# A change to a kernel

A Trainium2 kernel in raw Bass. Each change is traced through the code before it is run; then its result is given, and at the end why.

## The inputs

From the reference program:

~~~python
kernel_name = 'mk_adaln_attn_ffn_d1_seqx_r8_0cfcb1'
~~~

The reference program's inputs, by name, type and shape:

~~~text
x: float32 [8, 128, 128]
cond_1024: float32 [8, 128]
L0_cond_Wx: float32 [128, 128]
L0_cond_Wh: float32 [128, 128]
L0_cond_b: float32 [128]
L0_attn_latent_w: float32 [128, 36]
L0_attn_latent_b: float32 [36]
L0_attn_Wd_w: float32 [16, 128, 36]
L0_attn_Wd_b: float32 [16, 36]
L0_attn_out_w: float32 [576, 128]
L0_attn_out_b: float32 [128]
L0_cond2_conv_b: float32 [128]
L0_cond2_Wp: float32 [128, 128]
L0_cond2_bp: float32 [128]
L0_cond2_Ws: float32 [128, 64]
L0_cond2_bs: float32 [64]
L0_cond2_A_log: float32 [64]
L0_cond2_dt_log: float32 [64]
L0_cond2_Wo: float32 [64, 128]
L0_cond2_bo: float32 [128]
L0_ffn_Wqkv: float32 [6, 128, 3072]
L0_ffn_q_scale: float32 [6, 64]
L0_ffn_k_scale: float32 [6, 64]
L0_ffn_Wo: float32 [6, 1024, 128]
L0_ffn_ln_g: float32 [6, 128]
L0_ffn_ln_b: float32 [6, 128]
L0_ffn_W1: float32 [6, 128, 682]
L0_ffn_b1: float32 [6, 682]
L0_ffn_W2: float32 [6, 341, 128]
L0_ffn_b2: float32 [6, 128]
~~~

## The kernel

This version passes the check below. Parts that the changes do not touch are left out, as marked.

~~~python
from contextlib import ExitStack
import concourse.bass as bass
import numpy as np
from concourse import mybir
ALU = mybir.AluOpType
ACT = mybir.ActivationFunctionType
AX_X = mybir.AxisListType.X
F32 = mybir.dt.float32
BF16 = mybir.dt.bfloat16
F32R = mybir.dt.float32r
I32 = mybir.dt.int32
P = 128
# ... lines 13 to 35 left out
UPPER = -4096
# ... lines 37 to 40 left out
Q_TERMS = 7
# ... lines 42 to 67 left out
def parts_of(c, mask):
    c = np.float32(c)
    upper = (c.view(np.int32) & np.int32(mask)).view(np.float32)
    return float(upper), float(c - upper)
def heads_of(tile, n, d=FD):
    return tile.rearrange("p (h d) -> p h d", d=d)
def program(nc, A, out):
    ctx = ExitStack()
    with ctx:
        def sb(name, shape, dt=F32):
            return ctx.enter_context(nc.sbuf_tensor(name, shape, dt))
        def sem(name):
            return ctx.enter_context(nc.semaphore(name))
# ... lines 81 to 160 left out
        xmb = sb("xmb", [P, 2, D])
        stats = sb("stats", [P, 2, 6])
        mv = sb("mv", [P, 2])
        rstd = sb("rstd", [P, 2])
        xn = sb("xn", [P, D])
        xnT = sb("xnT", [D, T])
        gate_in = sb("gate_in", [P, FI])
        gate_g = sb("gate_g", [P, FI])
        hg = sb("hg", [P, FI])
        hgT = sb("hgT", [P, 3, T])
        o_fin = sb("o_fin", [P, NB, D])
        w_part = sb("w_part", [P, 2, 2, D], F32R)
        part = sb("part", [P, 2, NB])
        own_at = [0, 0]
        def own(which, *shape):
            size, at = int(np.prod(shape)), own_at[which]
            own_at[which] = at + size
            flat = bank[:, OWN_BANKS[which], at:at + size]
            if len(shape) == 1:
                return flat
            names = "abc"[:len(shape)]
            return flat.rearrange("p (%s) -> p %s" % (" ".join(names), " ".join(names)),
                                  **dict(zip(names[1:], shape[1:])))
        pre = own(0, NB)
        offset = sb("offset", [P, 2])
        offset16 = sb("offset16", [1, 2 * D + BANK], BF16)
        signs = sb("signs", [P, 2])
        f_keep = own(0, NB, 3, 4)
        f_add = sb("f_add", [P, NB, 3, 4])
        f_guess = own(0, NB, 3, 4)
        c_upper = sb("c_upper", [P, NB, 3, 3])
        f_part = sb("f_part", [P, 9 * NB, 2])
        z_upper = sb("z_upper", [P, NB])
        z_part = own(0, NB, 2)
        in_sq = sq[:].rearrange("p a n -> p (a n)")
        rest_seq = in_sq[:, 0:54 * NB].rearrange("p (n k) -> p n k", k=6)
        fix_keep = own(1, NB, 3, 10)
        fix_add = in_sq[:, 84 * NB:114 * NB].rearrange("p (n a k) -> p n a k", a=3, k=10)
        fix_trace = sb("fix_trace", [P, NB, 3, 10])
        q_keep = own(1, NB, Q_TERMS)
        q_seq = sb("q_seq", [P, NB, Q_TERMS])
        q_trace = own(0, NB, Q_TERMS)
        h_own = q_trace[:, :, Q_TERMS - 1]
        h_now = sb("h_now", [P, NB])
        den_upper = sb("den_upper", [P, NB])
        den_part = own(1, NB, 2)
        quot_part = sb("quot_part", [P, NB, 2])
        clamped, rc, q0, nq, small_x = (own(0, NB) for _ in range(5))
        q_tmp = sb("q_tmp", [P, 4, NB])
        diag = [tile[:] for tile in diag_tiles]
        tri = [tile[:] for tile in (qT, kT)]
        guess_x = b1[:].rearrange("p a n -> p (a n)")[:, 0:NB * (D + 1)].rearrange("p (n k) -> p n k", k=D + 1)
        x_part = [tile[:].rearrange("p b c -> p (b c)").rearrange("p (t n) -> p t n", n=NB) for tile in (X, X1)]
        w_tmp = qk[:, 0:2, 0:D]
        minus_eye = qk[:, 2, 0:P]
        adds = qkv_w[:, 1, :].rearrange("p (n i c) -> p n i c", n=NB, c=3)
        bias_at = adds[:, :, D - 1, 2]
        chain = qkv_w[:, 1, :].rearrange("p (n i) -> p n i", n=NB)
        guess_h = qkv_w[:, 0, 0:NB * D].rearrange("p (n k) -> p n k", n=NB)
        def bank_rows(which):
            return bank[:, which, :].rearrange("p (n k) -> p n k", k=D)
        minus_h = [bank_rows(which) for which in MINUS_BANKS_H]
        links_h = [bank[:, first:first + 3, :].rearrange("p c (n k) -> p n k c", k=D) for first in REST_BANKS_H]
        ring = nc.dram_tensor('diag_ring', (RING, P, 2, NB, D), F32, kind='Internal').ap()
        in_x = sem("in_x")
        in_rnn = sem("in_rnn")
        in_att = sem("in_att")
        in_gate = sem("in_gate")
        in_const = sem("in_const")
        in_w = sem("in_w")
        stored = sem("stored")
        pool_up = sem("pool_up")
        ones_ready = sem("ones_ready")
        xT_pe = sem("xT_pe")
        xT_sb = sem("xT_sb")
        cond_pe = sem("cond_pe")
        cond_ready = sem("cond_ready")
        bp_pe = sem("bp_pe")
        bpc_ready = sem("bpc_ready")
        rnn_const = sem("rnn_const")
# ... lines 241 to 246 stand in the diff
        minus_placed = [sem("minus_placed_h%d" % half) for half in range(2)]
        diag_upper_h = sem("diag_upper_h")
        diag_lower_h = [sem("diag_lower_h%d" % half) for half in range(2)]
        diag_x_ready = [sem("diag_x%d" % half) for half in range(2)]
        zeros_ready = sem("zeros_ready")
        diag_x_sent = sem("diag_x_sent")
        ring_clear = sem("ring_clear")
        tri_h_first = sem("tri_h_first")
        tri_h_second = sem("tri_h_second")
        tri_x = sem("tri_x")
        x_scanned = sem("x_scanned")
        less_guess = sem("less_guess_x")
        less_guess_h = sem("less_guess_h")
        tri_h_mid = sem("tri_h_mid")
        banks_begun = sem("banks_begun")
        sum_ready = [sem("sum_h"), sem("sum_x")]
        h_made = sem("h_made")
        h_static = sem("h_static")
        own_const = sem("own_const")
        guessed = sem("guessed_x")
        diff_ready = sem("diff_h")
        rest_ready = [sem("rest_h"), sem("rest_x")]
        rest_placed_x = sem("rest_placed_x")
        sum_placed_x = sem("sum_placed_x")
        x_folded = sem("x_folded")
        h_folded = sem("h_folded")
        a_q = sem("a_q")
        a_qT = sem("a_qT")
        a_kv = sem("a_kv")
        a_kvT = sem("a_kvT")
        a_kn = sem("a_kn")
        a_kna = sem("a_kna")
        a_s = sem("a_s")
        a_mx = sem("a_mx")
        a_sub = sem("a_sub")
        a_exp = sem("a_exp")
        a_pT = sem("a_pT")
        a_pTe = sem("a_pTe")
        a_pv = sem("a_pv")
        a_den = sem("a_den")
        a_rd = sem("a_rd")
        a_norm = sem("a_norm")
        a_zTe = sem("a_zTe")
        a_o = sem("a_o")
        a_x1 = sem("a_x1")
        a_kept = sem("a_kept")
        a_x1T = sem("a_x1T")
        a_x1Te = sem("a_x1Te")
        g_proj = sem("g_proj")
        g_pre = sem("g_pre")
        g_v = sem("g_v")
        g_a = sem("g_a")
        g_out = sem("g_out")
        g_y = sem("g_y")
        warm_ready = sem("warm_ready")
        xs_ready = sem("xs_ready")
        xT_ready = sem("xT_ready")
        xsT_ready = sem("xsT_ready")
        qkv_ready = sem("qkv_ready")
        sq_ready = sem("sq_ready")
        rot_ready = sem("rot_ready")
        ss_ready = sem("ss_ready")
        rot_sum = sem("rot_sum")
        rs_ready = sem("rs_ready")
        ln_link = sem("ln_link")
        qk_ready = sem("qk_ready")
        v_ready = sem("v_ready")
        qkT_ready = [sem("qT_ready"), sem("kT_ready")]
        qkT_copied = [sem("qT_copied"), sem("kT_copied")]
        s_ready = sem("s_ready")
        s_max = sem("s_max")
        s_less = sem("s_less")
        s_sub = sem("s_sub")
        s_exp = [sem("s_exp%d" % n) for n in range(2)]
        s_den = sem("s_den")
        s_rden = [sem("s_rden%d" % n) for n in range(2)]
        p_ready = sem("p_ready")
        pT_ready = [sem("pT_ready%d" % n) for n in range(2)]
        pT_copied = [sem("pT_copied%d" % n) for n in range(2)]
        attT_ready = [sem("attT_ready%d" % n) for n in range(2)]
# ... lines 327 to 466 left out
            for layer in range(2, DEPTH):
                sp.wait_ge(in_w, LAYER_LOADS * layer)
                sp.wait_ge(x_ready, NB * layer)
                load_layer(layer, layer % 2)
            sp.wait_ge(fin_ready, 1)
            sp.dma_start(out.rearrange("b t c -> t b c"), o_fin[:]).then_inc(stored, 16)
            sp.wait_ge(stored, 16)
        @block.gpsimd
        def _(pool):
            for tile in (f_add[:], rest_seq, fix_add):
                pool.memset(tile, 0.0)
            pool.memset(xT[:, T:T + 2, :], 0.0)
            pool.memset(offset[:, 0:1], -OFFSET)
            pool.memset(offset[:, 1:2], OFFSET)
            pool.memset(offset16[:, 0:D], 1.0)
            pool.memset(offset16[:, D:2 * D], -1.0)
            pool.memset(offset16[:, 2 * D:], OFFSET)
            pool.memset(signs[:, 0:1], 1.0)
            pool.memset(signs[:, 1:2], -1.0).then_inc(rnn_const, 1)
            pool.wait_ge(rnn_const, 1)
            for block_, series in enumerate(BLOCKS):
                if block_ != 1:
                    pool.memset(f_add[:, :, block_, 0:1], series[0])
                for r in range(3):
                    c = series[r + 1]
                    c_up, c_low = parts_of(c, -(1 << CLEAR[block_][r]))
                    pool.memset(f_add[:, :, block_, r + 1:r + 2], c)
                    pool.memset(c_upper[:, :, block_, r:r + 1], c_up)
                    pool.memset(rest_seq[:, 3 * block_ + r::9, 3:4], c_low)
            pool.memset(guess_x[:, :, 0:1], OFFSET).then_inc(rnn_const, 1)
            pool.memset(wd[:], 0.0)
            pool.memset(latw[:], 0.0)
            pool.memset(wdb[:], 0.0)
            pool.memset(latb[:], 0.0)
            pool.memset(outw[:], 0.0)
            pool.memset(kv[:], 0.0).then_inc(pool_up, 1)
            pool.wait_ge(in_const, IN_CONST)
            pool.tensor_copy(masks[:], masks32[:])
            pool.wait_ge(in_x, 64)
            pool.tensor_copy(eye16[:], eye[:])
            pool.memset(halfs[:], -0.5)
            pool.memset(eps[:], 1e-5)
            pool.memset(x1T[:], 0.0)
            pool.memset(xsT[:], 0.0)
            pool.memset(decay[:], 1.0).then_inc(pool_up, 1)
            pool.wait_ge(pool_up, 2)
            pool.memset(decay[:, :, 0:1], 0.0)
            for layer in range(DEPTH):
                for n in range(2):
                    pool.tensor_tensor(rope_l[:, layer, 2 * n:2 * n + 2, :], rope[:, 2 * n:2 * n + 2, :],
                                       qk_scale[:, n, layer, :].unsqueeze(1).to_broadcast([P, 2, FD]), ALU.mult)
            pool.wait_ge(cond_ready, 1)
            for k in range(NB):
                pool.tensor_scalar(conv_w[:, k, :], wp[:], condT[:, k:k + 1], None, ALU.mult)
            def triangle(n, src, half, done):
                rows = slice(4 * half, 4 * half + 4)
                pool.tensor_tensor(tri[n][:, rows, :], upto[:].unsqueeze(1).to_broadcast([P, 4, D]),
                                   src[:, rows].unsqueeze(2).to_broadcast([P, 4, D]), ALU.mult).then_inc(done, 1)
            def place_sums_x(half, count):
                rows = slice(4 * half, 4 * half + 4)
                src = guess_x[:, rows, 1:]
                pool.wait_ge(guessed, count)
                pool.tensor_tensor(adds[:, rows, :, 1], src,
                                   offset[:, 0:1].unsqueeze(2).to_broadcast([P, 4, D]), ALU.add)
                pool.tensor_scalar(adds[:, rows, 0:D - 1, 2], src[:, :, 0:D - 1], -1.0, OFFSET, ALU.mult, ALU.add).then_inc(
                    sum_placed_x, 1)
            def diagonal(n, d, half, values, done):
                rows = slice(4 * half, 4 * half + 4)
                pool.tensor_tensor(diag[n][:, d, rows, :], eye[:].unsqueeze(1).to_broadcast([P, 4, D]),
                                   values.unsqueeze(2).to_broadcast([P, 4, D]), ALU.mult).then_inc(done, 1)
            def at_step(m):
                return xT[:, bass.ds(m, 1), :].rearrange("p a n -> p (a n)")
            pool.wait_ge(in_x, 64)
            pool.tensor_scalar(minus_eye, eye[:], -1.0, None, ALU.mult).then_inc(rnn_const, 1)
            pool.wait_ge(xT_sb, 2)
            for half in range(2):
                triangle(1, xT[:, 0, :], half, tri_x)
            place_sums_x(0, 1)
            place_sums_x(1, 2)
            with pool.Fori(0, T) as t:
# ... lines 547 to 553 stand in the diff
                diagonal(0, 0, 1, part[:, 0, 4:8], diag_upper_h)
                pool.tensor_copy(hT[:, :, bass.ds(value(pool, t + HT_AT), 1)].rearrange("p n a -> p (n a)"), h_now[:]).then_inc(h_ready, 1)
                later = at_step(this)
                for half in range(2):
                    pool.wait_ge(sum_ready[1], counts[half])
                    triangle(1, later, half, tri_x)
                pool.wait_ge(x_scanned, this)
                place_sums_x(0, counts[2])
                place_sums_x(1, counts[3])
            pool.wait_ge(h_static, T + 1)
            pool.tensor_copy(hT[:, :, T + HT_AT], h_now[:]).then_inc(h_ready, 1)
            pool.wait_ge(in_att, IN_ATT)
            pool.wait_ge(xT_pe, 2)
            pool.tensor_tensor(x_tok[:], x_tok[:], outb[:].unsqueeze(1).to_broadcast([P, NB, D]),
                               ALU.add).then_inc(pool_up, 1)
            def keep(i, par, new, mid, old, ahead):
                if mid:
                    pool.wait_ge(a_x1, value(pool, i))
                    pool.tensor_copy(one(X1, value(pool, i - 1)), x1s[:, 1 - par, :]).then_inc(a_kept, 1)
            slots(pool, NB, 3, keep)
            def slot(i, par, new, score, mid, old, ahead):
                def link(ins, semaphore, count):
                    ins.then_inc(semaphore, 1)
                    pool.wait_ge(semaphore, count)
                i = value(pool, i)
                def rotated(c):
                    pool.wait_ge(rot_ready, four + (c + 1))
                    if score:
                        pool.wait_ge(qkT_ready[c % 2], value(pool, 2 * i + (c // 2 - 1)))
                    o, c_, s_ = (r.rearrange("p (h s d) -> p h s d", s=2, d=HALF)
                                 for r in (qk[:, c, :], rot_c[:, c % 2, :], rot_s[:, c % 2, :]))
                    pool.tensor_tensor(o, c_, s_[:, :, ::-1, :], ALU.add).then_inc(rot_sum, 1)
                def unit_length(c):
                    eight = value(pool, 8 * i)
                    heads_summed = value(pool, four + (c + 1))
                    pool.wait_ge(pool_up, 1)
                    pool.wait_ge(ss_ready, heads_summed)
                    link(pool.tensor_scalar(rs[:, c, :], ss[:, c, :], 1e-24, None, ALU.max), rs_ready, eight + (2 * c + 1))
                    link(pool.tensor_tensor(rs[:, c, :], rs[:, c, :], halfs[:, 0:8], ALU.pow),
                         rs_ready, eight + (2 * c + 2))
                def scaled(c):
                    pool.wait_ge(rot_sum, four + (c + 1))
                    pool.tensor_tensor(heads_of(qk[:, c, :], 8), heads_of(qk[:, c, :], 8),
                                       rs[:, c, :].unsqueeze(2).to_broadcast([P, 8, FD]),
                                       ALU.mult).then_inc(qk_ready, 1)
                def deviation():
                    pool.wait_ge(var_ready, i - 1)
                    link(pool.tensor_tensor(rstd[:, 0:1], mv[:, 1:2], eps[:], ALU.add), ln_link, i - 1)
                    pool.tensor_tensor(rstd[:, 1:2], rstd[:, 0:1], halfs[:, 0:1], ALU.pow).then_inc(rstd_ready, 1)
                def add_bias():
                    half = place(pool, i - 2)[2]
                    pool.tensor_tensor(xmb[:, par, :], xm[:, par, :], one(b2, half), ALU.add).then_inc(xmb_ready, 1)
                if new:
                    four = value(pool, 4 * i)
                if new:
                    rotated(0)
                    unit_length(0)
                    scaled(0)
                    rotated(1)
                    unit_length(1)
                    scaled(1)
                    rotated(2)
                    unit_length(2)
                    scaled(2)
                if mid:
                    deviation()
                if new:
                    rotated(3)
                    unit_length(3)
                    scaled(3)
                if mid:
                    add_bias()
            slots(pool, UNITS, 4, slot)
        @block.scalar
        def _(act):
            act.wait_ge(xT_pe, 2)
            act.copy(xT[:, 0:T, 4:8].rearrange("c t b -> c b t"), heads_of(bank[:, 1, :], 4, T)).then_inc(xT_sb, 1)
            act.wait_ge(bp_pe, 1)
            act.activation(bpc[:], bank[:, 3, 0:1], ACT.Identity, bias=bp[:], scale=1.0).then_inc(bpc_ready, 1)
            def lower_h(first):
                for n in (first, first + 1):
                    ins = act.activation(diag[0][:, 1, n, :], eye[:], ACT.Copy, scale=part[:, 1, n:n + 1])
                ins.then_inc(diag_lower_h[1], 1)
            def triangle_mid():
                for n in (2, 3):
                    ins = act.activation(tri[0][:, n, :], upto[:], ACT.Copy, scale=h_now[:, n:n + 1])
# ... lines 640 to 667 left out
            with act.Fori(0, T) as t:
                this, two = value(act, t + 1), value(act, 2 * t)
                counts = [value(act, two + n) for n in (1, 2, 3, 4)]
                act.wait_ge(h_static, this)
# ... lines 672 to 674 left out
                act.wait_ge(split_h, this)
# ... lines 676 to 679 left out
                act.wait_ge(diff_ready, this)
                act.wait_ge(x_folded, this)
                place_minus_h(0)
                lower_h(6)
                act.wait_ge(x_scanned, this)
# ... lines 685 to 689 left out
                act.wait_ge(x_scanned, this)
# ... lines 691 to 806 left out
                    square(1)
                if mid:
                    probs(0)
                    probs(1)
                if score:
                    turned(2)
                if old:
                    normed()
                table(ACT.Gelu, 1)
                if score:
                    turned(3)
                if new:
                    square(2)
                if mid:
                    probs(2)
                if new:
                    square(3)
                if mid:
                    probs(3)
                if old:
                    gelu()
                table(ACT.Exp, 2)
                if score:
                    exp_of_rows()
                if mid:
                    attended(1)
                if ahead:
                    bring(i + 1, 1 - par)
                if mid:
                    attended(0)
                if new:
                    values(0)
                if old:
                    hidden()
                if ahead:
                    shifted(i + 1, 1 - par)
                if score:
                    exp_of_heads()
                if new:
                    values(1)
            bring(0, 0)
            shifted(0, 0)
            act.copy(warm[:], eye[:, 0:2]).then_inc(warm_ready, 1)
            act.wait_ge(warm_ready, 1)
            slots(act, UNITS, 4, slot)
        @block.vector
        def _(dve):
            dve.memset(ones_row[:], 1.0).then_inc(ones_ready, 1)
            dve.memset(o_fin[:], 0.0).then_inc(zeros_ready, 1)
            dve.wait_ge(xT_pe, 1)
            dve.tensor_copy(xT[:, 0:T, 0:4].rearrange("c t b -> c b t"), heads_of(bank[:, 0, :], 4, T)).then_inc(xT_sb, 1)
            dve.wait_ge(cond_pe, 1)
            dve.tensor_copy(condT[:], bank[:, 2, 0:NB]).then_inc(cond_ready, 1)
            dve.wait_ge(cond_ready, 1)
            dve.tensor_copy(h_own, condT[:]).then_inc(h_made, 1)
            dve.memset(f_keep, 0.0)
            dve.memset(fix_keep, 0.0)
            dve.memset(q_keep, 0.0).then_inc(own_const, 1)
            dve.wait_ge(own_const, 1)
            dve.memset(f_keep[:, :, 1, 0:1], 1.0)
            dve.memset(fix_keep[:, :, 1, 0:1], 1.0)
            for link in (2, 3):
                dve.memset(fix_keep[:, :, :, link:10:3], 1.0)
            dve.memset(q_keep[:, :, 1:Q_TERMS - 1], 1.0).then_inc(own_const, 1)
            dve.wait_ge(own_const, 2)
            count = [0]
            def step(ins):
                count[0] += 1
                ins.then_inc(rnn_op, 1)
                return count[0]
            def after(n):
                dve.wait_ge(rnn_op, n)
            def upper(dst, src):
                return step(dve.tensor_scalar(dst.bitcast(I32), src.bitcast(I32), UPPER, None, ALU.bitwise_and))
            def tt(dst, a, b, op):
                return step(dve.tensor_tensor(dst, a, b, op))
            def open_step(this):
                dve.wait_ge(h_made, this)
                if not isinstance(this, int):
                    dve.wait_ge(h_ready, value(dve, this - 1))
# ... lines 887 to 895 stand in the diff
                dve.wait_ge(guess_copied, count)
                dve.tensor_scalar(dst[:, :, 0:1], guess_h[:, rows, 0:1], -1.0, None, ALU.mult)
                dve.tensor_tensor(dst[:, :, 1:], bank_rows(GUESS_BANKS_H[half])[:, :, 0:D - 1], guess_h[:, rows, 1:],
                                  ALU.subtract).then_inc(diff_ready, 1)
            def fold_x(half):
                rows = slice(4 * half, 4 * half + 4)
                return dve.tensor_reduce(minus_h[half][:, :, D - 1], chain[:, rows, :], AX_X, ALU.add)
            def fold_h(half):
                return dve.tensor_reduce(pre[:, 4 * half:4 * half + 4], links_h[half], mybir.AxisListType.XY, ALU.add)
            def placed_x(halves):
                dve.wait_ge(rest_placed_x, halves)
                dve.wait_ge(sum_placed_x, halves)
            def products(dst, a, b):
                return tt(dst, a.unsqueeze(3).to_broadcast([P, a.shape[1], 2, 2]),
                          b.unsqueeze(2).to_broadcast([P, a.shape[1], 2, 2]), ALU.mult)
            def tanh():
                xc, big, q0_big, xt = (q_tmp[:, n, :] for n in range(4))
                cells = [P, NB, 3, 3]
                n_x = step(dve.tensor_scalar(clamped, pre, TANH_CLAMP, -TANH_CLAMP, ALU.min, ALU.max))
                n_x = step(dve.tensor_scalar(xc, pre, TANH_CLAMP, -TANH_CLAMP, ALU.min, ALU.max))
                after(n_x)
                one_, other = (a.unsqueeze(2).unsqueeze(3).to_broadcast(cells) for a in (clamped, xc))
                n_z = tt(f_keep[:, :, :, 1:4], one_, other, ALU.mult)
                n_w = tt(fix_keep[:, :, :, 1:10:3], one_, other, ALU.mult)
                after(n_z)
                z = f_keep[:, :, 0, 1]
                n_f = step(dve.tensor_tensor_scan(
                    f_guess.rearrange("p n a k -> p (n a k)"), f_keep.rearrange("p n a k -> p (n a k)"),
                    f_add[:].rearrange("p n a k -> p (n a k)"), 0.0, ALU.mult, ALU.add))
                n_b = step(dve.tensor_scalar(big, z, SMALL_SQ, None, ALU.is_ge))
                n_u = upper(z_upper[:], z)
                upper(z_part[:, :, 0], z)
                after(n_b)
                n_s = step(dve.scalar_tensor_tensor(out=small_x, in0=big, scalar=0.0, in1=pre, op0=ALU.is_equal,
                                                    op1=ALU.mult))
                after(n_u)
                n_v = tt(z_part[:, :, 1], z, z_upper[:], ALU.subtract)
                after(n_f)
                low, high = f_guess[:, :, :, 0:3], f_guess[:, :, :, 1:4]
                halves = f_part[:].rearrange("p (n a k) c -> p n a k c", a=3, k=3)
                n_h = upper(halves[:, :, :, :, 0], low)
                num, den = f_guess[:, :, 1, 3], f_guess[:, :, 2, 3]
                n_rc = step(dve.reciprocal(rc, den))
                n_xt = tt(xt, xc, num, ALU.mult)
                after(n_h)
                n_l = tt(halves[:, :, :, :, 1], low, halves[:, :, :, :, 0], ALU.subtract)
                n_d = upper(den_upper[:], den)
                upper(den_part[:, :, 0], den)
                tt(rest_seq[:, :, 0].rearrange("p (n a k) -> p n a k", a=3, k=3), c_upper[:], high, ALU.subtract)
                after(n_l)
                n_p = tt(rest_seq.rearrange("p n k -> p (n k)").rearrange("p (n m c) -> p n m c", n=NB, c=3)[:, :, :, 1:3],
                         f_part[:].rearrange("p (n k) c -> p n (k c)", n=NB).unsqueeze(3).to_broadcast([P, NB, 18, 2]),
                         z_part.unsqueeze(2).to_broadcast([P, NB, 18, 2]), ALU.mult)
                after(n_xt)
                n_nq = step(dve.scalar_tensor_tensor(out=nq, in0=xt, scalar=-1.0, in1=rc, op0=ALU.mult, op1=ALU.mult))
                n_q0 = tt(q0, xt, rc, ALU.mult)
                after(n_p)
                links = fix_add.rearrange("p n a k -> p (n a) k")[:, :, 1:10].rearrange("p m (r c) -> p m r c", c=3)
                n_r = step(dve.tensor_reduce(links[:, :, :, 0], rest_seq.rearrange("p (m k) c -> p m k c", k=3), AX_X, ALU.add))
                after(n_nq)
                n_h = upper(quot_part[:, :, 0], nq)
                n_g = tt(links[:, :, :, 1:3], high.rearrange("p n a k -> p (n a) k").unsqueeze(3).to_broadcast([P, 3 * NB, 3, 2]),
                         signs[:].unsqueeze(1).unsqueeze(1).to_broadcast([P, 3 * NB, 3, 2]), ALU.mult)
                after(n_d)
                n_e = tt(den_part[:, :, 1], den, den_upper[:], ALU.subtract)
                after(max(n_r, n_g))
                n_t = step(dve.tensor_tensor_scan(
                    fix_trace[:].rearrange("p n a k -> p (n a k)"), fix_keep.rearrange("p n a k -> p (n a k)"),
                    fix_add.rearrange("p n a k -> p (n a k)"), 0.0, ALU.mult, ALU.add))
                n_l = tt(quot_part[:, :, 1], nq, quot_part[:, :, 0], ALU.subtract)
                n_b = tt(q0_big, q0, big, ALU.mult)
                tt(q_keep[:, :, Q_TERMS - 1], rc, big, ALU.mult)
                after(n_l)
                products(q_seq[:, :, 1:5].rearrange("p n (a b) -> p n a b", b=2), quot_part[:], den_part)
                after(n_b)
                tt(q_seq[:, :, Q_TERMS - 1], q0_big, small_x, ALU.add)
                after(n_t)
                tt(q_seq[:, :, 0], clamped, fix_trace[:, :, 1, 8], ALU.mult)
                after(tt(q_seq[:, :, 5], nq, fix_trace[:, :, 2, 9], ALU.mult))
                dve.tensor_tensor_scan(
# ... lines 976 to 980 left out
            for n, w in enumerate((wh, wx)):
                w_upper = w_tmp[:, n, :]
                after(upper(w_upper, w[:]))
                dve.tensor_copy(w_part[:, n, 0], w_upper)
                dve.tensor_tensor(w_part[:, n, 1], w[:], w_upper, ALU.subtract).then_inc(w_split, 1)
            dve.wait_ge(xT_sb, 2)
            after(upper(x_part[0], xT[:, 0:T, :]))
            dve.tensor_tensor(x_part[1], xT[:, 0:T, :], x_part[0], ALU.subtract).then_inc(x_split, 1)
            dve.tensor_copy(bias_at, rnn_b[:].to_broadcast([P, NB])).then_inc(x_split, 1)
            open_step(1)
            with dve.Fori(0, T // UNROLL) as turn:
                count[0] = 0
                dve.sem_clear(rnn_op)
                for u in range(UNROLL):
                    t = UNROLL * turn + u
                    this, two = value(dve, t + 1), value(dve, 2 * t)
# ... lines 997 to 1002 left out
                    for half, done in ((0, x_folded), (1, x_scanned)):
                        dve.wait_ge(done, this)
                        dve.wait_ge(rest_ready[0], counts[half])
                        dve.wait_ge(minus_placed[half], this)
# ... lines 1007 to 1010 left out
            def maxima(n, ready, done_max, done_sub, count):
# ... lines 1012 to 1015 left out
                dve.tensor_tensor(prob[:, 1024 * n:1024 * n + 1024].rearrange("p (h t) -> p h t", t=T), scores,
                                  mx[:, n, :].unsqueeze(2).to_broadcast([P, 8, T]), ALU.subtract).then_inc(done_sub, 1)
# ... lines 1018 to 1076 left out
            def slot(i, par, new, score, mid, old, ahead):
# ... lines 1078 to 1099 left out
                def subtract():
# ... lines 1101 to 1149 left out
                def norm():
                    dve.wait_ge(rstd_ready, i - 1)
                    dve.tensor_scalar(xn[:, 0:64], mine[:, 0:64], mv[:, 0:1], rstd[:, 1:2], ALU.subtract, ALU.mult)
                    dve.tensor_scalar(xn[:, 64:128], bank[:, 6, 0:64], mv[:, 0:1], rstd[:, 1:2], ALU.subtract,
# ... lines 1154 to 1159 left out
                if score:
                    maximum(0, s_max)
                    subtract()
# ... lines 1163 to 1199 left out
        def _(pe):
# ... lines 1201 to 1251 left out
            with pe.Fori(0, T) as t:
                this, two = value(pe, t + 1), value(pe, 2 * t)
                counts = [value(pe, two + n) for n in (1, 2, 3, 4)]
                landed = value(pe, 16 * t + 32)
                pe.wait_ge(tri_h_first, this)
                sums_h(0, 0, 2)
                pe.wait_ge(tri_h_mid, this)
                sums_h(0, 2, 4)
                less_offset_h(0).then_inc(sum_ready[0], 1)
                pe.wait_ge(tri_h_second, this)
                sums_h(1, 4, 8)
                less_offset_h(1).then_inc(sum_ready[0], 1)
                for half in range(2):
                    if half == 0:
                        pe.wait_ge(diff_ready, this)
                    else:
                        pe.wait_ge(guess_copied, counts[1])
                        pe.wait_ge(less_guess_h, this)
                        pe.matmul(bank_rows(REST_BANKS_H[1])[:, :, 1:], eye[:], guess_h[:, 4:8, 0:D - 1], start=False,
                                  stop=True, skip_group_check=True)
                    for d, made, count in ((0, diag_upper_h, counts[half]), (1, diag_lower_h[half], (this, counts[1])[half])):
# ... lines 1273 to 1568 left out
~~~

## The check

Each version is built for the chip and then run in the instruction-level simulator with its race detector on. The run must end, and the outputs must be finite and agree with the reference within bounds. A version can fail by a data race, a semaphore race, a deadlock, NaN or inf, wrong values, a read of memory that it has not written, or a refusal by the build. The simulator fills memory that was never written with NaN and refuses most reads of bytes that still belong to an earlier tile.

## Change 1, to the kernel above

~~~diff
--- before.py
+++ after.py
@@ -241,6 +241,7 @@
         w_split = sem("w_split")
         rnn_op = sem("rnn_op")
         h_ready = sem("h_ready")
+        upper_h = sem("upper_h")
         split_h = sem("split_h")
         x_split = sem("x_split")
         guess_copied = sem("guess_copied_h")
@@ -547,7 +548,11 @@
                 this, two = value(pool, t + 1), value(pool, 2 * t)
                 counts = [value(pool, two + n) for n in (1, 2, 3, 4)]
                 pool.wait_ge(h_static, this)
+                pool.tensor_scalar(part[:, 0, :].bitcast(I32), h_now[:].bitcast(I32), UPPER, None,
+                                   ALU.bitwise_and).then_inc(upper_h, 1)
                 triangle(0, h_now[:], 1, tri_h_second)
+                pool.wait_ge(upper_h, this)
+                pool.tensor_tensor(part[:, 1, :], h_now[:], part[:, 0, :], ALU.subtract).then_inc(split_h, 1)
                 pool.wait_ge(split_h, this)
                 diagonal(0, 0, 0, part[:, 0, 0:4], diag_upper_h)
                 diagonal(0, 1, 0, part[:, 1, 0:4], diag_lower_h[0])
@@ -887,9 +892,6 @@
                 dve.tensor_copy(h_now[:], h_own).then_inc(h_static, 1)
                 dve.tensor_tensor(tri[0][:, 0:2, :], upto[:].unsqueeze(1).to_broadcast([P, 2, D]),
                                   h_own[:, 0:2].unsqueeze(2).to_broadcast([P, 2, D]), ALU.mult).then_inc(tri_h_first, 1)
-                n_u = upper(part[:, 0, :], h_own)
-                after(n_u)
-                dve.tensor_tensor(part[:, 1, :], h_own, part[:, 0, :], ALU.subtract).then_inc(split_h, 1)
             def difference_h(half, count):
                 rows = slice(4 * half, 4 * half + 4)
                 dst = bank_rows(REST_BANKS_H[half])
~~~

### Trace

1. The hunks, in order.
- Hunk 1 adds one semaphore, `upper_h`.
- Hunk 2, in Pool's recurrence loop, adds an I32 `bitwise_and` from `h_now` into `part[:, 0, :]` (inc `upper_h`). After the existing triangle it adds a wait on `upper_h` and an fp32 subtract into `part[:, 1, :]` (inc `split_h`).
- Hunk 3 removes from DVE's `open_step` the masking `upper(...)`, its `after(n_u)` and the subtract that incremented `split_h`.

2. Does `upper_h` count correctly? Its only increment is the mask, once per trip. t=0 gives 1 and the wait asks `this`=1; t=63 gives 64 for 64; the last trip gives T for T. The wait sits between the write of `part[:, 0, :]` and its read by the subtract. It closes the read-after-write on Pool, which the Trainium skill's GPSIMD page wants across cores; here each core also stays on its own partitions.

3. Is `split_h` short? Formerly `open_step(1)` gave 1, and later calls raised it by one each. Now trip t raises it to t+1, and Pool then waits `split_h >= this`. ACT waits `act.wait_ge(split_h, this)` in its loop, at most T. The former T+1-th increment, if the last `open_step` made one, has no printed waiter. No cycle appears: the producing instructions precede Pool's own wait, and in their own trip they wait only for `h_static` and for `upper_h`, which Pool's mask raises before the subtract.

4. Are the bytes of `h_now` ready and kept? DVE writes them with `tensor_copy(h_now[:], h_own).then_inc(h_static, 1)`, and Pool waits `h_static >= this` first. The next overwrite waits `h_ready >= this - 1` in its own numbering. That increment is on Pool's `hT` copy, later in the same FIFO queue than mask and subtract. For step 2, DVE needs `h_ready` 1, from trip 0's copy. The overwrite is held.

5. Can Pool overwrite `part` while it is still read? Pool's own `diagonal` readers raise `diag_upper_h` and `diag_lower_h[0]`, and PE takes both before its remainder matmuls. ACT reads `part[:, 1, 6:8]` in `lower_h(6)`, whose last instruction increments `diag_lower_h[1]`. PE takes that count before its remainder matmuls; DVE waits `rest_ready[0]` for both halves before the folds, then makes the next h. Pool's next mask waits for the following `h_static`. ACT's lines 676 to 679 are left out; a read there before `lower_h(6)` precedes it in ACT's FIFO and is covered too.

6. Does the removal of `after(n_u)` expose `dve.sem_clear(rnn_op)`? That wait used to cover all `rnn_op` increments at a turn's end. In `tanh`, `after(tt(q_seq[:, :, 5], ...))` waits for the latest count, so every earlier increment has arrived. The final scan's increment is in left-out lines, but `open_step` begins with `dve.wait_ge(h_made, this)`. Before turn 0, the last printed use is `after(upper(x_part[0], ...))`, again the latest count; the two operations behind it increment `x_split`. On the printed lines the clear finds nothing pending. Python's `count` falls with the removed step, so later thresholds shift together.

7. Memory of the new operands: `part` and `h_now` come from `sb(...)`, so both are SBUF. The removed code read `h_own`, which lies in PSUM through `own(0, ...)`; GpSimd cannot access that. Using the copy `h_now` avoids it. The copy is fp32 to fp32, so the values are the same, and no PSUM bank is added.

8. Is the mask itself legal on Pool? The instruction is `tensor_scalar` with both views `bitcast(I32)`, immediate -4096 and `ALU.bitwise_and`. Every printed mask in the passing code goes through `upper`, a DVE instruction. Printed Pool arithmetic is `mult`, `add`, `max` and `pow`. The Trainium skill's page on DVE scalar operands and raw-bit mode describes exact 32-bit AND and raw immediates for the Vector engine. The GPSIMD page says the ordinary elementwise path computes in fp32, and its stated integer exception is a 32-bit `TENSOR_TENSOR` add, not a bitwise `tensor_scalar`. Nothing cited gives Pool a raw 32-bit path. The Trainium skill does not say outright that the build rejects it, so this stays open and is the strongest suspicion.

9. The subtract on Pool is plain fp32 `tensor_tensor` in SBUF, as the adds there are. Subtracting the masked head leaves exact low bits, so it adds no error if the mask is right.

10. Weighing: the counts, `h_now` lifetime, `part` reuse and `rnn_op` clear hold. The remaining exposure is a 32-bit bitwise operation placed on GpSimd, where only the Vector engine has documented raw-bit behaviour. The likeliest outcome is a refusal at build, before any simulation. If Pool does accept the operation, the synchronisation supports a pass, with `pool.wait_ge(upper_h, this)` closing the riskiest new read.

Verdict before the run: the build refuses it (chance of passing: 30 in 100).

### Result

The version was refused by the build.

~~~text
AssertionError: tensor_scalar on nc.gpsimd: op0=bitwise_and and op1=bypass must each be one of bypass, add, subtract, mult, max, min, is_equal, is_gt, is_ge, is_le, is_lt, the Pool engine's TENSOR_SCALAR op set (neuron-cc: NCC_IXCG966 "Instruction engine check failed (Pool)"; a bit-vector op pair is a Vector-engine-only form there, NCC_IBIR766). not_equal and the bit-vector ops run on nc.vector.tensor_scalar; divide, pow, mod and abs_max on neither engine's tensor_scalar
  line 1569, in kernel: program(nc, aps, out)
  line 475, in program: @block.gpsimd
  line 551, in _: pool.tensor_scalar(part[:, 0, :].bitcast(I32), h_now[:].bitcast(I32), UPPER, None,
~~~

## Trying a fix

Step 8 found this: the message names `op0=bitwise_and` at line 551, Pool's mask, outside Pool's `TENSOR_SCALAR` set. The repair must mask on Vector, from `h_own`, and raise `upper_h` there; Pool keeps the subtract. No other printed Pool instruction masks.

~~~diff
--- before.py
+++ after.py
@@ -549,6 +549,4 @@
                 counts = [value(pool, two + n) for n in (1, 2, 3, 4)]
                 pool.wait_ge(h_static, this)
-                pool.tensor_scalar(part[:, 0, :].bitcast(I32), h_now[:].bitcast(I32), UPPER, None,
-                                   ALU.bitwise_and).then_inc(upper_h, 1)
                 triangle(0, h_now[:], 1, tri_h_second)
                 pool.wait_ge(upper_h, this)
@@ -892,5 +890,7 @@
                 dve.tensor_copy(h_now[:], h_own).then_inc(h_static, 1)
                 dve.tensor_tensor(tri[0][:, 0:2, :], upto[:].unsqueeze(1).to_broadcast([P, 2, D]),
-                                  h_own[:, 0:2].unsqueeze(2).to_broadcast([P, 2, D]), ALU.mult).then_inc(tri_h_first, 1)
+                                   h_own[:, 0:2].unsqueeze(2).to_broadcast([P, 2, D]), ALU.mult).then_inc(tri_h_first, 1)
+                dve.tensor_scalar(part[:, 0, :].bitcast(I32), h_own.bitcast(I32), UPPER, None,
+                                  ALU.bitwise_and).then_inc(upper_h, 1)
             def difference_h(half, count):
                 rows = slice(4 * half, 4 * half + 4)
~~~

The mask returns to the engine that ran it before, and `upper_h` rises once per `open_step`, so Pool's wait for `this` covers the bytes. The next mask waits `h_ready`, raised by Pool behind its subtract and diagonals. A possible extra count T+1 follows Pool's last wait. The remaining risk is left-out use of `rnn_op` around `sem_clear`, or a left-out reader of `part`; both look covered, so a pass is likely. Chance of passing: 88 in 100.

The patched version passed the check.

The pass confirms that DVE may run the mask, and that the counts and order of `upper_h` and `split_h` satisfy the check; the patched version was not run on a chip. The patch cures the fault for the check, with no extra wait. It gives up moving the mask to Pool, while the subtract stays there. The left-out uses of `rnn_op` and `part` remain unread, and no run tested either hunk alone.

## Why change 1 failed

The rule is that an engine must offer the ALU operation for the very instruction that carries it. It comes from the builder's op set for `tensor_scalar` on `nc.gpsimd`, tested while the Pool block is traced, before any semaphore or data order. Before the change, `upper` issued the mask through `dve.tensor_scalar`, and so kept it on an engine that has the bit-vector operations.

On a chip. The build refuses this version, so no program exists and nothing reaches a chip.

The trace in hindsight. The forecast of a refusal was right, and step 8 decided it. It inferred the refusal from the engines that the printed masks use and from what the skill pages give for each engine; the message turns that into an explicit op set. The refused build tested none of the counts, lifetimes and clears of steps 2 to 6. The patched version ran with them, but with the mask and the increment of `upper_h` on DVE, so step 2's case of a Pool mask stayed untested. Steps 3, 5 and 6 leaned partly on left-out lines, among them the last `open_step` call, the lines between ACT's `split_h` wait and `lower_h(6)`, PE's waits before its remainder matmuls, and the final scan's increment.

To carry over. When a change moves an instruction to another engine, check its ALU operation against that engine's op set for that very instruction, as well as its memory and semaphores. A bitwise `tensor_scalar` belongs on the Vector engine; the builder refuses it on Pool.
